# A change to a kernel

A Trainium2 kernel in raw Bass. Each change is traced through the code before it is run; then its result is given, and at the end why.

## The inputs

From the reference program:

~~~python
kernel_name = 'mk_conv_seq_d4_conv_nchw16_77a9bd'
~~~

The reference program's inputs, by name, type and shape:

~~~text
x: float32 [4, 16, 512, 512]
L0_conv_pos_w: float32 [16, 1, 3, 3]
L0_conv_pos_b: float32 [16]
L0_conv_alpha1: float32 [1, 1, 16]
L0_conv_beta1: float32 [1, 1, 16]
L0_conv_color1: float32 [16, 16]
L0_conv_qkv_w: float32 [48, 16]
L0_conv_qkv_b: float32 [48]
L0_conv_proj_w: float32 [16, 16]
L0_conv_proj_b: float32 [16]
L0_conv_alpha2: float32 [1, 1, 16]
L0_conv_beta2: float32 [1, 1, 16]
L0_conv_color2: float32 [16, 16]
L0_conv_fc1_w: float32 [64, 16]
L0_conv_fc1_b: float32 [64]
L0_conv_fc2_w: float32 [16, 64]
L0_conv_fc2_b: float32 [16]
L1_conv_w1: float32 [16, 16, 3, 3]
L1_conv_b1: float32 [16]
L1_conv_w2: float32 [16, 16, 3, 3]
L1_conv_b2: float32 [16]
L2_conv_w1: float32 [16, 16, 3, 3]
L2_conv_b1: float32 [16]
L2_conv_w2: float32 [16, 16, 3, 3]
L2_conv_b2: float32 [16]
L3_conv_w1: float32 [16, 16, 3, 3]
L3_conv_b1: float32 [16]
L3_conv_w2: float32 [16, 16, 3, 3]
L3_conv_b2: float32 [16]
~~~

## The kernel

This version passes the check below. Parts that the changes do not touch are left out, as marked.

~~~python
from contextlib import ExitStack
import concourse.bass as bass
from concourse import mybir
F32 = mybir.dt.float32
ACT = mybir.ActivationFunctionType
ALU = mybir.AluOpType
AX = mybir.AxisListType
P = 128
C = 16
R = 8
TAPS = 3
IMAGES, H, W = 4, 512, 512
BPI = H // R
NB = 4
# ... lines 15 to 18 left out
EDGE = TAPS * 2 * C
# ... lines 20 to 23 left out
def clear_borders(nc, tiles, cleared):
    for tile in tiles:
        for c0 in (0, W):
            nc.gpsimd.memset(tile[:, :, c0:c0 + 2], 0.0).then_inc(cleared, 1)
def load_edges(q, tile, above, below, g, done):
    for tap in range(TAPS):
        for t, src, skip in ((0, above, 0), (1, below, 2)):
            p0 = (tap * 2 + t) * C
            q.dma_start(tile[p0:p0 + C, :, TAPS - 1 - tap:TAPS - 1 - tap + W],
                        src[:, bass.ds(padded(g) + skip, NB), :]).then_inc(done, 16)
EDGE_LOADS = 2 * TAPS
def convolve(nc, out, taps, x, edge, first_wait=None):
# ... lines 36 to 40 left out
    for n in range(NB):
        last = nc.tensor.matmul(out[n][:, :], taps[0:EDGE, TAPS, :], edge[:, n, 1:1 + W], start=False, stop=True)
    return last
def within(t, first, end):
    return not isinstance(t, int) or first <= t < end
# ... lines 46 to 54 left out
def zero_borders(nc, padded_tensors, edge_tensors):
    with ExitStack() as ctx:
        zeros = ctx.enter_context(nc.sbuf_tensor("zeros", [P, IMAGES + 1, W], F32))
# ... lines 58 to 61 left out
        def _(dve):
            nc.vector.memset(zeros[:, :, :], 0.0).then_inc(zeroed, 1)
        @block.sync
        def _(sp):
            sp.wait_ge(zeroed, 1)
            n = 0
            for t in padded_tensors:
                sp.dma_start(t.rearrange("b p x -> p b x")[:, ::BPI + 1, :], zeros[:, :, :]).then_inc(stored, 16)
                n += 1
            for e in edge_tensors:
                for which in range(2):
                    sp.dma_start(e[which].rearrange("b c x -> c b x")[:, ::BPI + 1, :],
                                 zeros[0:C, :, :]).then_inc(stored, 16)
                    n += 1
            sp.wait_ge(stored, 16 * n)
def position_conv(nc, x, taps_d, center_d, bias_d, edges, y):
    with ExitStack() as ctx:
        sb = lambda name, shape: ctx.enter_context(nc.sbuf_tensor(name, shape, F32))
        sem = lambda name: ctx.enter_context(nc.semaphore(name))
        taps = sb("pos_taps", [P, TAPS + 1, P])
# ... lines 82 to 86 left out
        ps = [[ctx.enter_context(nc.psum_tensor(f"pos_ps{s}_{n}", [P, W], F32)) for n in range(NB)] for s in range(2)]
        weights_in, weights_ready, cleared, edges_made = sem("p_win"), sem("p_wready"), sem("p_clear"), sem("p_edges")
        x_in = [sem(f"p_x_in{s}") for s in range(UNROLL)]
        e_in = [sem(f"p_e_in{s}") for s in range(UNROLL)]
        conv_done, y_ready = sem("p_conv"), sem("p_y")
        y_out = [sem(f"p_y_out{s}") for s in range(2)]
        block = ctx.enter_context(nc.Block())
        @block.sync
        def _(sp):
            sp.dma_start(taps[:, :, :], taps_d).then_inc(weights_in, 16)
            sp.dma_start(center[:, :], center_d).then_inc(weights_in, 16)
            sp.dma_start(bias[:, :], bias_d).then_inc(weights_in, 16)
            for which, row in ((0, 0), (1, R - 1)):
                for b in range(IMAGES):
                    at = b * (BPI + 1) + 1
                    sp.dma_start(edges[which, at:at + BPI].rearrange("i c w -> i c w"),
                                 x[b].rearrange("c (i r) w -> r i c w", r=R)[row]).then_inc(edges_made, 16)
            sp.wait_ge(cleared, 2 * 2 * UNROLL)
            def load(t, s, half):
                if isinstance(t, int) and t >= GROUPS:
                    return
                if not isinstance(t, int) or t >= UNROLL:
                    sp.wait_ge(conv_done, t - UNROLL + 1)
                for r in range(R):
                    src = x.rearrange("b c h w -> c b (h w)")
# ... lines 112 to 114 left out
                    sp.dma_start(xt[s][r * C:(r + 1) * C, :, 1:1 + W], win).then_inc(x_in[s], 16)
                if isinstance(t, int) and t == 0:
                    sp.wait_ge(edges_made, 16 * 2 * IMAGES)
# ... lines 118 to 121 left out
        def _(pool):
            clear_borders(nc, xt + et, cleared)
            def store(t, s, half):
                pool.wait_ge(y_ready, (t + 1))
                for r in range(R):
                    dst = y.rearrange("b (c r) w -> r c b w", r=R)[r][:, bass.ds(padded(t) + 1, NB), :]
                    pool.dma_start(dst, yt[s % 2][r * C:(r + 1) * C, :, :]).then_inc(y_out[s % 2], 16)
# ... lines 129 to 132 left out
        def _(dve):
            dve.wait_ge(weights_in, 48)
            nc.vector.tensor_tensor(taps[:, 1, :], taps[:, 1, :], center[:, :], ALU.add).then_inc(weights_ready, 1)
        @block.tensor
        def _(pe):
            pe.wait_ge(weights_ready, 1)
            def conv(t, s, half):
# ... lines 140 to 144 left out
                convolve(nc, ps[s % 2], taps, xt[s], et[s], edge_wait).then_inc(conv_done, 1)
            steps(pe, conv, GROUPS - 1)
        @block.scalar
        def _(act):
            act.wait_ge(weights_in, 48)
            def evacuate(t, s, half):
# ... lines 151 to 153 left out
                for n in range(NB):
                    last = nc.scalar.activation(yt[s % 2][:, n, :], ps[s % 2][n][:, :], ACT.Identity, bias=bias[:, 0:1])
                last.then_inc(y_ready, 1)
            steps(act, evacuate, GROUPS - 1)
def residual_pair(nc, name, taps1_d, taps2_d, b1_d, b2_d, src, src_rows_inner, dst, dst_image, h_edges):
    with ExitStack() as ctx:
        sb = lambda what, shape: ctx.enter_context(nc.sbuf_tensor(f"{name}_{what}", shape, F32))
        sem = lambda what: ctx.enter_context(nc.semaphore(f"{name}_{what}"))
# ... lines 162 to 168 left out
        ps1 = [ctx.enter_context(nc.psum_tensor(f"{name}_ps1_{n}", [P, W], F32)) for n in range(NB)]
        ps2 = [ctx.enter_context(nc.psum_tensor(f"{name}_ps2_{n}", [P, W], F32)) for n in range(NB)]
        weights_in, cleared = sem("weights_in"), sem("cleared")
        x_in, xe_in = [sem(f"x_in{s}") for s in range(UNROLL)], [sem(f"xe_in{s}") for s in range(UNROLL)]
        he_in = [sem(f"he_in{s}") for s in range(2)]
        conv1_done, h_ready, h_edges_out = sem("conv1_done"), sem("h_ready"), sem("h_edges_out")
        conv2_done, y_ready = sem("conv2_done"), sem("y_ready")
        y_out = [sem(f"y_out{s}") for s in range(2)]
# ... lines 177 to 181 left out
        def _(sp):
            for tile, d in ((taps1[:, :, :], taps1_d), (taps2[:, :, :], taps2_d), (b1[:, :], b1_d), (b2[:, :], b2_d)):
                sp.dma_start(tile, d).then_inc(weights_in, 16)
            sp.wait_ge(cleared, CLEARED)
            if src_rows_inner:
                above, below = (src.rearrange("b (c r) w -> r c b w", r=R)[r] for r in (R - 1, 0))
            else:
                above, below = (src.rearrange("b (r c) w -> r c b w", r=R)[r] for r in (R - 1, 0))
            def load(t, s, half):
                if within(t, UNROLL, GROUPS):
                    sp.wait_ge(y_ready, t - UNROLL + 1)
                blocks = bass.ds(padded(t) + 1, NB)
                if src_rows_inner:
                    for r in range(R):
                        sp.dma_start(xt[s][r * C:(r + 1) * C, :, 1:1 + W],
                                     src.rearrange("b (c r) w -> r c b w", r=R)[r][:, blocks, :]).then_inc(x_in[s], 16)
                else:
                    sp.dma_start(xt[s][:, :, 1:1 + W], src[blocks].rearrange("b p w -> p b w")).then_inc(x_in[s], 16)
                load_edges(sp, xe[s], above, below, t, xe_in[s])
            steps(sp, load, GROUPS - 1)
        @block.gpsimd
        def _(pool):
            clear_borders(nc, xt + xe + ht + he, cleared)
            pool.wait_ge(cleared, CLEARED)
            def move(t, s, half):
                if within(t, 0, GROUPS):
                    pool.wait_ge(h_ready, t + 1)
                    for which, p0 in ((0, 0), (1, P - C)):
                        pool.dma_start(h_edges[which].rearrange("b c w -> c b w")[:, bass.ds(padded(t) + 1, NB), :],
                                       ht[s][p0:p0 + C, :, 1:1 + W]).then_inc(h_edges_out, 16)
                if within(t, 1, GROUPS + 1):
                    g, gs = t - 1, (s - 1) % 2
                    pool.wait_ge(h_edges_out, 32 * min(t + 1, GROUPS) if isinstance(t, int) else 32 * (t + 1))
                    if within(t, 3, GROUPS + 1):
# ... lines 216 to 218 left out
                if within(t, 3, GROUPS + 3):
                    g, gs = t - 3, (s - 3) % 2
                    pool.wait_ge(y_ready, t - 2)
                    if dst_image:
                        image = dst.rearrange("b c h w -> c b (h w)")[:, g // GPI, bass.ds(g % GPI * (NB * R * W), NB * R * W)]
# ... lines 224 to 226 left out
                    else:
                        pool.dma_start(dst[bass.ds(padded(g) + 1, NB)].rearrange("b p w -> p b w"),
# ... lines 229 to 233 left out
        def _(pe):
            pe.wait_ge(weights_in, 64)
            def conv(t, s, half):
                if within(t, 0, GROUPS):
                    pe.wait_ge(x_in[s], (t // UNROLL + 1) * 16 * x_loads)
                    if within(t, 1, GROUPS):
# ... lines 240 to 242 left out
                if within(t, LAG, GROUPS + LAG):
                    gs = (s - LAG) % UNROLL
                    pe.wait_ge(h_ready, t - LAG + 1)
                    if within(t, LAG + 1, GROUPS + LAG):
# ... lines 247 to 251 left out
        def _(act):
            act.wait_ge(weights_in, 64)
            act.wait_ge(cleared, CLEARED)
            def hidden(t, s, half):
                act.wait_ge(conv1_done, t + 1)
                if within(t, UNROLL, GROUPS):
                    act.wait_ge(conv2_done, t - UNROLL + 1)
                    act.wait_ge(h_edges_out, 32 * (t - UNROLL + 1))
                for n in range(NB):
                    last = nc.scalar.activation(ht[s][:, n, 1:1 + W], ps1[n][:, :], ACT.Relu, bias=b1[:, 0:1])
                last.then_inc(h_ready, 1)
            steps(act, hidden, GROUPS - 1)
        @block.vector
        def _(dve):
            dve.wait_ge(weights_in, 64)
            dve.wait_ge(cleared, CLEARED)
            def residual(t, s, half):
                if not within(t, LAG, GROUPS + LAG):
# ... lines 270 to 272 left out
                if within(t, LAG + 2, GROUPS + LAG):
                    dve.wait_ge(y_out[gs % 2], (half - 1) * 16 * y_stores)
                for n in range(NB):
                    last = nc.vector.scalar_tensor_tensor(yt[gs % 2][:, n, :], ps2[n][:, :], b2[:, 0:1],
                                                          xt[gs][:, n, 1:1 + W], ALU.add, ALU.add)
                last.then_inc(y_ready, 1)
            steps(dve, residual, GROUPS + LAG - 1)
SB = P // C
WS = 8
TOK = WS * WS
PAIRS = SB // 2
UW = 128
WIN = UW // WS
UPS = W // UW
UNITS = IMAGES * BPI // SB * UPS
HALF = 512
HALVES = 2
HW_ = UW // HALVES
WPH = WIN // HALVES
HEADS, HD = 2, C // 2
HID = 64
# ... lines 294 to 301 stand in the diff
        bank = lambda name: ctx.enter_context(nc.psum_tensor("at_ps_" + name, [P, 512], F32))
        scores, scores_t, weighted, misc = ([bank(f"{n}{i}") for i in range(2)] for n in ("s", "t", "o", "m"))
        w = {name: sb(name, list(d.shape)) for name, d in w_d.items()}
        wqkv = sb("wqkv", [P, 3, P])
        bqkv = sb("bqkv", [P, 3])
        w1, b1 = sb("w1", [P, PAIRS, P]), sb("b1", [P, 1])
# ... lines 308 to 322 stand in the diff
        att_t = [sb(f"att_t{s}", [P, WIN, P]) for s in range(2)]
        z = sb("z", [P, HALVES, HALF])
        hid = sb("hid", [P, HALVES, PAIRS, HALF])
        yt = [sb(f"y{s}", [P, R, UW]) for s in range(2)]
        with ExitStack() as c2:
            sem2 = lambda name: c2.enter_context(nc.semaphore("prep_" + name))
            loaded, scaled, product, copied, cleared = (sem2(n) for n in ("loaded", "scaled", "product", "copied", "cleared"))
            block = c2.enter_context(nc.Block())
            @block.sync
            def _(sp):
                for name, d in w_d.items():
                    sp.dma_start(w[name][tuple(slice(None) for _ in d.shape)], d).then_inc(loaded, 16)
# ... lines 335 to 351 stand in the diff
                                            HD ** -0.5 if i == 0 else 1.0, ALU.mult, ALU.mult).then_inc(scaled, 1)
                dve.wait_ge(product, 1)
                nc.vector.tensor_copy(wqkv[:, :, :], misc[0][:, 0:3 * P].rearrange("p (i c) -> p i c", i=3)).then_inc(copied, 1)
                nc.vector.tensor_tensor(bqkv[:, :], misc[1][:, 0:3], cols[:, 4:7], ALU.add).then_inc(copied, 1)
                dve.wait_ge(copied, 2)
                nc.vector.tensor_scalar(bqkv[:, 0:1], bqkv[:, 0:1], HD ** -0.5, None, ALU.mult).then_inc(copied, 1)
                for p in range(PAIRS):
                    nc.vector.tensor_scalar(scratch[:, p, :], w["fc1"][:, p, :], cols[:, 2:3], None, ALU.mult).then_inc(scaled, 1)
                dve.wait_ge(product, 2)
                nc.vector.tensor_copy(w1[:, :, :], misc[0][:, :].rearrange("p (i c) -> p i c", i=PAIRS)).then_inc(copied, 1)
                nc.vector.tensor_tensor(bproj[:, :], misc[1][:, 3:4], cols[:, 7:8], ALU.add).then_inc(copied, 1)
                dve.wait_ge(copied, 5)
                nc.vector.tensor_tensor(by[:, :], bproj[:, :], cols[:, 9:10], ALU.add).then_inc(copied, 1)
                dve.wait_ge(product, 3)
                nc.vector.tensor_tensor(b1[:, :], misc[1][:, 4:5], cols[:, 8:9], ALU.add).then_inc(copied, 1)
            @block.tensor
            def _(pe):
                pe.wait_ge(loaded, 16 * len(w_d))
                cols = w["cols"]
                for i in range(3):
                    nc.tensor.matmul(misc[1][:, i:i + 1], w["qkv"][:, i, :], cols[:, 1:2], start=True, stop=True)
                pe.wait_ge(scaled, 3)
                for i in range(3):
                    last = nc.tensor.matmul(misc[0][:, i * P:(i + 1) * P], w["color1"][:, :], scratch[:, i, :], start=True, stop=True)
                last.then_inc(product, 1)
                pe.wait_ge(copied, 3)
                pe.wait_ge(scaled, 3 + PAIRS)
                for a in range(2):
                    nc.tensor.matmul(misc[1][:, 3:4], w["proj"][:, a, :], bqkv[:, 2:3], start=(a == 0), stop=(a == 1))
                for p in range(PAIRS):
                    last = nc.tensor.matmul(misc[0][:, p * P:(p + 1) * P], w["color2"][:, :], scratch[:, p, :], start=True, stop=True)
                last.then_inc(product, 1)
# ... lines 384 to 402 stand in the diff
        has_in = lambda u: within(u, 0, UNITS)
        def unit_at(sup, quarter):
            return lambda t: t[bass.ds(sup * SB + sup // (BPI // SB) + 1, SB)].rearrange(
                "b (c r) w -> (b c) r w", r=R)[:, :, bass.ds(quarter * UW, UW)]
        def run(eng, body, lag=0):
            for u in range(4):
                v = max(u - lag, 0)
                body(u, u % 2, unit_at(v // UPS, v % UPS))
            with eng.Fori(2, UNITS // 2) as k:
                m = k - lag // 2
                for s in range(2):
                    body(k * 2 + s, s, unit_at(m // 2, m % 2 * 2 + s))
            for u in range(UNITS, LAST + 1):
                v = u - lag
                body(u, u % 2, unit_at(v // UPS, v % UPS))
        @block.sync
        def _(sp):
            def move(u, s, window):
                if not has_in(u):
                    return
                if within(u, 2, UNITS):
# ... lines 424 to 445 stand in the diff
            def store(u, s, window):
                if has_in(u):
                    pool.wait_ge(x_in[s], (u // 2 + 1) * 16)
                    if within(u, 1, UNITS):
                        pool.wait_ge(v_done, 4 * u)
                    for h in range(HEADS):
                        nc.gpsimd.tensor_tensor(x_twice[:, :, h, :].rearrange("p w (r x) -> p w r x", x=WS),
                                                xt[s][:, :, :].rearrange("p r (w x) -> p w r x", x=WS),
                                                ones[:, :].unsqueeze(2).unsqueeze(3).to_broadcast([P, WIN, R, WS]),
                                                ALU.mult).then_inc(x_copied, 1)
                if has_mlp(u):
# ... lines 457 to 472 stand in the diff
        def columns(t, half):
            return t[:, :, half * HW_:(half + 1) * HW_]
        def by_window(t, half):
            return columns(t, half).rearrange("p r (w x) -> p w r x", x=WS)
# ... lines 477 to 485 stand in the diff
                c = u - 2
                for half in PROJ.get(i, ()):
                    pe.wait_ge(att_t_ready, 4 * c + 4)
                    if half == 1:
                        if has_in(u - 1):
                            pe.wait_ge(v_ready, 4 * u)
                        else:
                            pe.wait_ge(y_ready, HALVES * c)
                    for a in range(2):
                        last = nc.tensor.matmul(misc[half][:, :], w["proj"][:, a, :],
                                                att_t[s][:, half * WPH:(half + 1) * WPH, a * TOK:(a + 1) * TOK],
                                                start=(a == 0), stop=(a == 1))
                    last.then_inc(projected, 1)
                for j in range(FC1_JOBS if i == FC1 else 0):
                    half, p = divmod(j, PAIRS)
                    if j < 2:
                        pe.wait_ge(z_ready, HALVES * c + j + 1)
                    else:
                        pe.wait_ge(hid_ready, FC1_JOBS * c + j - 1)
                    nc.tensor.matmul(misc[j % 2][:, :], w1[:, p, :], z[:, half, :], start=True, stop=True).then_inc(fc1_done, 1)
                if i in FC2:
# ... lines 507 to 514 stand in the diff
                    half, which = divmod(QK[i], 2)
                    if QK[i] == 0:
                        pe.wait_ge(x_in[s], (u // 2 + 1) * 16)
                    if QK[i] > 0:
                        pe.wait_ge(qk_parted, 4 * u + QK[i])
                    elif has_mlp(u):
                        pe.wait_ge(y_ready, HALVES * (u - 2) + 2)
                    elif u == 1:
                        pe.wait_ge(v_ready, 4)
                    nc.tensor.matmul(misc[1][:, :], wqkv[:, which, :], by_window(xt[s], half), start=True, stop=True)\
                        .then_inc(qk_done, 1)
                if i in V:
                    if V[i] == 0:
                        pe.wait_ge(x_copied, HEADS * (u + 1))
                        pe.wait_ge(qk_parted, 4 * u + 4)
                    else:
                        pe.wait_ge(v_ready, 4 * u + V[i])
                    for j in range(4):
                        both = x_twice[:, 4 * V[i] + j, :, :].rearrange("p h n -> p (h n)")
                        last = nc.tensor.matmul(misc[1][:, j * P:(j + 1) * P], both, wqkv[:, 2, :], start=True, stop=True)
                    last.then_inc(v_done, 1)
            def attend(u, s, i):
# ... lines 537 to 563 stand in the diff
                    for p in range(PAIRS):
                        c0 = (j % 2 * PAIRS + p) * 2 * VC
                        last = nc.tensor.matmul(weighted[j // 2 % 2][:, c0:c0 + 2 * VC], probs[j % 3][:, p * P:(p + 1) * P],
                                                vt[s][:, j, 2 * p:2 * p + 2, :], start=True, stop=True)
                    last.then_inc(pv_done, 1)
                j = turn_at(i)
                if j is not None:
                    pe.wait_ge(att_ready, WIN // 2 * b + j + 1)
                    if j > 0 and j % 2 == 0:
                        pe.wait_ge(att_t_ready, 4 * b + j // 2)
                    elif j == 0 and has_mlp(u):
                        pe.wait_ge(y_ready, HALVES * (u - 2) + 1)
                    for n in range(2):
                        last = nc.tensor.transpose(misc[0][:, (j % 2 * 2 + n) * P:(j % 2 * 2 + n + 1) * P],
                                                   att[j % 2][:, n, :], w["eye"][:, :])
                    last.then_inc(att_turned, 1)
# ... lines 580 to 588 left out
        @block.scalar
        def _(act):
            def step(u, s, _):
                for i in range(SLICES):
                    for j in range(FC1_JOBS if i == FC1 and has_mlp(u) else 0):
                        act.wait_ge(fc1_done, FC1_JOBS * (u - 2) + j + 1)
                        if within(u, 3, UNITS + 2) and j % PAIRS == 0:
                            act.wait_ge(fc2_done, HALVES * (u - 3) + j // PAIRS + 1)
                        nc.scalar.activation(hid[:, j // PAIRS, j % PAIRS, :], misc[j % 2][:, :], ACT.Gelu,
                                             bias=b1[:, 0:1]).then_inc(hid_ready, 1)
# ... lines 599 to 607 stand in the diff
                    b, q = u - 1, turned_at(i)
                    if q is not None:
                        act.wait_ge(att_turned, WIN // 2 * b + 2 * q + 2)
                        if q == 0 and within(u, 3, UNITS + 1):
# ... lines 612 to 622 stand in the diff
            def mlp(u, s, i):
                c = u - 2
                for half in PROJ.get(i, ()):
                    dve.wait_ge(projected, HALVES * c + half + 1)
                    if within(u, 3, UNITS + 2) and half == 0:
                        dve.wait_ge(y_ready, HALVES * c)
                    nc.vector.tensor_tensor(
                        z[:, half, :].rearrange("p (r w x) -> p r w x", r=R, x=WS),
                        misc[half][:, :].rearrange("p (w r x) -> p r w x", r=R, x=WS),
                        columns(xt[s], half).rearrange("p r (w x) -> p r w x", x=WS), ALU.add).then_inc(z_ready, 1)
                if i in FC2:
                    half = FC2[i]
                    if half == 0 and within(u, 4, UNITS + 2):
                        dve.wait_ge(y_out[s], (8 * (u - s) - 16) if not isinstance(u, int) else 16 * (u // 2 - 1))
                    dve.wait_ge(fc2_done, HALVES * c + half + 1)
                    nc.vector.scalar_tensor_tensor(
                        columns(yt[s], half), misc[half][:, :].rearrange("p (r x) -> p r x", r=R), by[:, 0:1],
                        z[:, half, :].rearrange("p (r x) -> p r x", r=R), ALU.add, ALU.add).then_inc(y_ready, 1)
# ... lines 641 to 648 stand in the diff
                if i in V:
                    dve.wait_ge(v_done, 4 * u + V[i] + 1)
                    if V[i] == 0 and within(u, 2, UNITS):
                        dve.wait_ge(pv_done, WIN * (u - 1))
                    nc.vector.tensor_tensor(vt[s][:, 4 * V[i]:4 * V[i] + 4, :, 0:C].rearrange("p w g c -> p (w g) c"),
                                            misc[1][:, :].rearrange("p (w c) -> p w c", c=C),
                                            w["head_mask"][:, :].unsqueeze(1).to_broadcast([P, 4 * SB, C]),
                                            ALU.mult).then_inc(v_ready, 1)
            def attend(u, s, i):
# ... lines 658 to 671 stand in the diff
                    tile = weighted[j % 2][:, 0:2 * SB * VC].rearrange("p (g c) -> p g c", c=VC)
                    nc.vector.reciprocal(inv[j % 2][:, :, :], tile[:, :, C:VC]).then_inc(inv_ready, 1)
                    dve.wait_ge(inv_ready, WIN // 2 * b + j + 1)
                    if within(u, 2, UNITS + 1) or j >= 2:
                        dve.wait_ge(att_turned, WIN // 2 * b + j - 1)
                    nc.vector.tensor_tensor(
                        att[j % 2][:, :, :].rearrange("p w (g h d) -> p (w g) h d", h=HEADS, d=HD),
                        tile[:, :, 0:C].rearrange("p g (h d) -> p g h d", h=HEADS),
                        inv[j % 2][:, :, :].unsqueeze(3).to_broadcast([P, 2 * SB, HEADS, HD]),
                        ALU.mult).then_inc(att_ready, 1)
            def step(u, s, _):
                for i in range(SLICES):
                    if has_att(u):
                        attend(u, s, i)
                    if has_mlp(u):
                        mlp(u, s, i)
# ... lines 688 to 694 stand in the diff
    h_edges = [dram(f"edges_h{i}", [2, PB, C, W]) for i in range(3)]
# ... lines 696 to 707 stand in the diff
    from concourse import mybir as _mybir
    from concourse.bass_utils import run_bass_kernel_spmd as _run
    def banded(w):
        t = np.zeros((P, TAPS + 1, P), np.float32)
        for r in range(R):
            cols = slice(r * C, (r + 1) * C)
            for ky in range(3):
                for kx in range(3):
                    r_in, m = r + ky - 1, w[:, :, ky, kx].T
                    if 0 <= r_in < R:
                        t[r_in * C:(r_in + 1) * C, kx, cols] = m
                    else:
                        p0 = (kx * 2 + (r_in == R)) * C
                        t[p0:p0 + C, TAPS, cols] = m
        return t
    a = {k: np.asarray(v) for k, v in inputs.items()}
    depthwise = np.zeros((C, C, 3, 3), np.float32)
    depthwise[np.arange(C), np.arange(C)] = a["L0_conv_pos_w"][:, 0]
    arrays = {"x": np.ascontiguousarray(a["x"]), "pos_taps": banded(depthwise), "eye": np.eye(P, dtype=np.float32),
              "pos_b": np.tile(a["L0_conv_pos_b"], R).reshape(P, 1),
              "taps": np.stack([banded(a[f"L{i}_conv_w{j}"]) for i in (1, 2, 3) for j in (1, 2)]),
              "conv_b": np.stack([np.tile(a[f"L{i}_conv_b{j}"], R).reshape(P, 1) for i in (1, 2, 3) for j in (1, 2)])}
    def diagonal(m, blocks=range(SB)):
        t = np.zeros((P, P), np.float32)
# ... lines 732 to 754 stand in the diff
    nc = _bacc.Bacc("TRN2", target_bir_lowering=False, num_devices=1)
    args = [nc.dram_tensor("in_" + k, arrays[k].shape, _mybir.dt.from_np(arrays[k].dtype), kind="ExternalInput").ap()
            for k in _ORDER]
    args.append(nc.dram_tensor("out", (IMAGES, C, H, W), F32, kind="ExternalOutput").ap())
    program(nc, *args)
    r = _run(nc, [{"in_" + k: v for k, v in arrays.items()}], core_ids=[0])
    return r.results[0]["out"]
~~~

## The check

Each version is built for the chip and then run in the instruction-level simulator with its race detector on. The run must end, and the outputs must be finite and agree with the reference within bounds. A version can fail by a data race, a semaphore race, a deadlock, NaN or inf, wrong values, a read of memory that it has not written, or a refusal by the build. The simulator fills memory that was never written with NaN and refuses most reads of bytes that still belong to an earlier tile. The race detector takes semaphore waits and drains, with what follows from them, as order. Queue order serves between TensorE's matmuls and transposes, except in the row-tile case below; on another engine it does not order a compute instruction's write after an earlier compute instruction's read, whatever the distance. It also counts as data races, when nothing orders them, two engines on one PSUM bank and 32-partition quadrant, reads included; two matmuls from different row tiles of one tiling mode into one bank and quadrant; and two Pool instructions in which different Q7 cores both read or both write the same 16 partitions, the cores being counted from each operand's start partition. A wait on an engine's compute instruction covers its earlier compute instructions. Most reads of SBUF or PSUM bytes last written under another tensor's name are refused, padding included.

## Change 1, to the kernel above

~~~diff
--- before.py
+++ after.py
@@ -294,8 +294,11 @@
 VC = C + HEADS
 PARTS = 3
 KROWS = PARTS * 2 * C
+TOPS = PAIRS * HEADS
+TOP_SCALE = 1024.0
 F16 = mybir.dt.float16
-def attention_mlp(nc, w_d, x, qk_dram, y):
+BF16 = mybir.dt.bfloat16
+def attention_mlp(nc, w_d, x, y):
     with ExitStack() as ctx:
         sb = lambda name, shape, dt=F32: ctx.enter_context(nc.sbuf_tensor("at_" + name, shape, dt))
         sem = lambda name: ctx.enter_context(nc.semaphore("at_" + name))
@@ -308,15 +311,16 @@
         bproj, by = sb("bproj", [P, 1]), sb("by", [P, 1])
         scratch = sb("scratch", [P, PAIRS, P])
         xt = [sb(f"x{s}", [P, R, UW]) for s in range(2)]
-        qk_split = [sb(f"qk{s}", [P, 4, HALVES * HALF], F16) for s in range(2)]
+        qk_split = sb("qk", [P, 4, HALVES * HALF], F16)
         q_sided = sb("q_sided", [P, 2, WIN, 2, TOK], F16)
+        k_headed = sb("k_headed", [P, 2, WIN, HEADS, TOK], F16)
         ones = sb("ones", [P, WIN])
         x_twice = sb("x_twice", [P, WIN, HEADS, TOK])
-        qs = [sb(f"qs{s}", [KROWS, PAIRS, WIN * 2 * TOK], F16) for s in range(2)]
-        ks = [sb(f"ks{s}", [KROWS, HEADS, PAIRS, HALVES * HALF], F16) for s in range(2)]
+        qs = [sb(f"qs{s}", [KROWS + TOPS, PAIRS, WIN * 2 * TOK], F16) for s in range(2)]
+        ks = [sb(f"ks{s}", [KROWS + TOPS, PAIRS, WIN, HEADS * TOK], F16) for s in range(2)]
         vt = [sb(f"v{s}", [P, WIN, SB, VC]) for s in range(2)]
-        top = [sb(f"max{i}", [P, PAIRS * HEADS]) for i in range(2)]
-        shifted = [sb(f"shifted{i}", [P, 512]) for i in range(2)]
+        top = [sb(f"max{i}", [P, PAIRS * HEADS], BF16) for i in range(2)]
+        eye16 = sb("eye16", [P, P], BF16)
         probs = [sb(f"probs{i}", [P, 512]) for i in range(3)]
         inv = [sb(f"inv{i}", [P, 2 * SB, HEADS]) for i in range(2)]
         att = [sb(f"att{i}", [P, 2, P]) for i in range(2)]
@@ -335,17 +339,22 @@
             @block.gpsimd
             def _(pool):
                 nc.gpsimd.memset(ones[:, :], 1.0).then_inc(cleared, 1)
-                for t in ks:
-                    nc.gpsimd.memset(t[:, :, :, :], 0.0).then_inc(cleared, 1)
                 for t in vt:
                     nc.gpsimd.memset(t[:, :, :, :], 0.0).then_inc(cleared, 1)
-                pool.wait_ge(cleared, 5)
+                pool.wait_ge(cleared, 3)
                 for t in vt:
                     for h in range(HEADS):
                         nc.gpsimd.memset(t[h * TOK:(h + 1) * TOK, :, :, C + h:C + h + 1], 1.0).then_inc(cleared, 1)
             @block.vector
             def _(dve):
                 dve.wait_ge(loaded, 16 * len(w_d))
+                nc.vector.tensor_copy(eye16[:, :], w["eye"][:, :])
+                for t in ks:
+                    for p in range(PAIRS):
+                        nc.vector.tensor_copy(
+                            t[KROWS:, p, :, :].rearrange("k w (h n) -> k w h n", h=HEADS),
+                            w["top_rows"][KROWS:KROWS + TOPS, p, :].unsqueeze(1).unsqueeze(3).to_broadcast(
+                                [TOPS, WIN, HEADS, TOK]))
                 cols = w["cols"]
                 for i in range(3):
                     nc.vector.tensor_scalar(scratch[:, i, :], w["qkv"][:, i, :], cols[:, 0:1],
@@ -384,19 +393,18 @@
                 pe.wait_ge(copied, 5)
                 nc.tensor.matmul(misc[1][:, 4:5], w["fc1"][:, 0, :], cols[:, 3:4], start=True, stop=False)
                 nc.tensor.matmul(misc[1][:, 4:5], w1[:, 0, :], bproj[:, 0:1], start=False, stop=True).then_inc(product, 1)
-        x_copied, q_sided_ready = sem("x_copied"), sem("q_sided_ready")
+        x_copied, placed_ready = sem("x_copied"), sem("placed_ready")
         x_in = [sem(f"x_in{s}") for s in range(2)]
-        qk_parted, qk_out = sem("qk_parted"), sem("qk_out")
+        qk_parted = sem("qk_parted")
         qk_in = [sem(f"qk_in{s}") for s in range(2)]
-        projected, qk_done, v_done, s_done, t_done, pv_done, att_turned = (sem(n) for n in (
-            "projected", "qk_done", "v_done", "s_done", "t_done", "pv_done", "att_turned"))
-        qk_high, v_ready, max_ready, shifted_ready, probs_ready, inv_ready, att_ready, att_t_ready = (sem(n) for n in (
-            "qk_high", "v_ready", "max_ready", "shifted_ready", "probs_ready", "inv_ready", "att_ready", "att_t_ready"))
+        projected, qk_done, v_done, s_done, top_turned, t_done, pv_done, att_turned = (sem(n) for n in (
+            "projected", "qk_done", "v_done", "s_done", "top_turned", "t_done", "pv_done", "att_turned"))
+        qk_high, v_ready, max_ready, top_placed, probs_ready, inv_ready, att_ready, att_t_ready = (sem(n) for n in (
+            "qk_high", "v_ready", "max_ready", "top_placed", "probs_ready", "inv_ready", "att_ready", "att_t_ready"))
         z_ready, fc1_done, hid_ready, fc2_done, y_ready = (sem(n) for n in ("z_ready", "fc1_done", "hid_ready", "fc2_done", "y_ready"))
         y_out = [sem(f"y_out{s}") for s in range(2)]
         block = ctx.enter_context(nc.Block())
-        QK_LOADS = PARTS * (1 + 2 * HEADS)
-        QN, KN = WIN * 2 * TOK, HALVES * HALF
+        QK_MOVES = PARTS * PAIRS * 2
         LAST = UNITS + 1
         has_mlp = lambda u: within(u, 2, UNITS + 2)
         has_att = lambda u: within(u, 1, UNITS + 1)
@@ -424,22 +432,16 @@
                     sp.wait_ge(z_ready, HALVES * (u - 1))
                 sp.dma_start(xt[s][:, :, :], window(x)).then_inc(x_in[s], 16)
                 if within(u, 2, UNITS):
-                    sp.wait_ge(s_done, WIN * (u - 1))
-                sp.wait_ge(qk_parted, 4 * u + 4)
-                sp.dma_start(qk_dram[s][:, 2 * QN:], qk_split[s][:, 2:4, :].rearrange("p i n -> p (i n)")).then_inc(qk_out, 16)
-                sp.wait_ge(q_sided_ready, 4 * u + 4)
-                sp.dma_start(qk_dram[s][:, 0:2 * QN], q_sided[:, :, :, :, :].rearrange("p i w a n -> p (i w a n)")).then_inc(qk_out, 16)
-                sp.wait_ge(qk_out, 32 * (u + 1))
-                sides = qk_dram[s].rearrange("(p a c) n -> a c p n", a=2, c=C)
-                pair = qk_dram[s].rearrange("(p q) n -> q p n", q=2 * C)
-                for part in range(PARTS):
-                    iq, ik = int(part == 1), int(part == 2)
-                    sp.dma_start(qs[s][part * 2 * C:(part + 1) * 2 * C, :, :], pair[:, :, iq * QN:(iq + 1) * QN]).then_inc(qk_in[s], 16)
-                    for side in range(2):
-                        for h in range(HEADS):
-                            row = (part * 2 + side) * C + h * HD
-                            sp.dma_start(ks[s][row:row + HD, h, :, :], sides[side][h * HD:(h + 1) * HD, :,
-                                         2 * QN + ik * KN:2 * QN + (ik + 1) * KN]).then_inc(qk_in[s], 16)
+                    sp.wait_ge(t_done, WIN * (u - 1))
+                for which, src, dst in ((1, k_headed, ks[s]), (0, q_sided, qs[s])):
+                    sp.wait_ge(placed_ready, 8 * u + 8 - 4 * which)
+                    for part in range(PARTS):
+                        low = int(part == 1 + which)
+                        for p in range(PAIRS):
+                            stack = dst[part * 2 * C:(part + 1) * 2 * C, p]
+                            sp.dma_start(stack.rearrange("k w n -> k (w n)") if which else stack,
+                                         src[p * 2 * C:(p + 1) * 2 * C, low, :, :, :].rearrange("p w a n -> p (w a n)"))\
+                                .then_inc(qk_in[s], 16)
             run(sp, move)
         @block.gpsimd
         def _(pool):
@@ -457,16 +459,19 @@
                     pool.wait_ge(y_ready, HALVES * (u - 1))
                     pool.dma_start(window(y), yt[s][:, :, :]).then_inc(y_out[s], 16)
                 if has_in(u):
-                    pool.wait_ge(qk_parted, 4 * u + 3)
-                    if within(u, 1, UNITS):
-                        pool.wait_ge(qk_out, 32 * u)
-                    for part in range(2):
-                        for side in range(2):
-                            nc.gpsimd.tensor_tensor(q_sided[:, part, :, side, :],
-                                                    qk_split[s][:, part, :].rearrange("p (w n) -> p w n", n=TOK),
-                                                    w["sides"][:, side:side + 1].unsqueeze(2).to_broadcast([P, WIN, TOK]),
-                                                    ALU.mult)\
-                                .then_inc(q_sided_ready, 1)
+                    pool.wait_ge(qk_parted, 4 * u + 4)
+                    if within(u, 2, UNITS):
+                        pool.wait_ge(qk_in[1 - s], 8 * QK_MOVES * (u - s) + s * 16 * QK_MOVES if not isinstance(u, int)
+                                     else 16 * QK_MOVES * ((u + 1) // 2))
+                    elif u == 1:
+                        pool.wait_ge(qk_in[0], 16 * QK_MOVES)
+                    for which, dst, marks in ((1, k_headed, w["key_heads"]), (0, q_sided, w["sides"])):
+                        for part in range(2):
+                            for copy in range(2):
+                                nc.gpsimd.tensor_tensor(dst[:, part, :, copy, :],
+                                                        qk_split[:, 2 * which + part, :].rearrange("p (w n) -> p w n", n=TOK),
+                                                        marks[:, copy:copy + 1].unsqueeze(2).to_broadcast([P, WIN, TOK]),
+                                                        ALU.mult).then_inc(placed_ready, 1)
             run(pool, store, lag=2)
             for s in range(2):
                 pool.wait_ge(y_out[s], 16 * UNITS // 2)
@@ -477,9 +482,9 @@
         SLICES = WIN + 8
         PROJ, FC1, FC2, QK, V = {1: (0, 1)}, 2, {4: 0, 5: 1}, {6: 0, 7: 1, 8: 2, 9: 3}, {11: 0, 13: 1, 15: 2, 17: 3}
         FC1_JOBS = HALVES * PAIRS
-        turn_at = lambda i: (i - 7) // 2 if i >= 7 and i % 2 == 1 and (i - 7) // 2 < WIN // 2 else None
-        turned_at = lambda i: (i - 9) // 4 if i >= 9 and i % 4 == 1 else None
-        normalize_at = lambda i: (i - 5) // 2 if i >= 5 and i % 2 == 1 and (i - 5) // 2 < WIN // 2 else None
+        turn_at = lambda i: (i - 8) // 2 if i >= 8 and i % 2 == 0 and (i - 8) // 2 < WIN // 2 else None
+        turned_at = lambda i: (i - 11) // 4 if i >= 11 and i % 4 == 3 else None
+        normalize_at = lambda i: (i - 6) // 2 if i >= 6 and i % 2 == 0 and (i - 6) // 2 < WIN // 2 else None
         @block.tensor
         def _(pe):
             def mlp(u, s, i):
@@ -507,8 +512,8 @@
                     half = FC2[i]
                     pe.wait_ge(hid_ready, FC1_JOBS * c + FC1_JOBS - 1 + half)
                     for p in range(PAIRS):
-                        last = nc.tensor.matmul(misc[half][:, :], w["fc2"][:, p, :], hid[:, half, p, :],
-                                                start=(p == 0), stop=(p == PAIRS - 1))
+                        last = nc.tensor.matmul(misc[half][p * 2 * C:(p + 1) * 2 * C, :], w["fc2"][:, :],
+                                                hid[:, half, p, :], start=True, stop=True)
                     last.then_inc(fc2_done, 1)
             def project(u, s, i):
                 if i in QK:
@@ -537,27 +542,32 @@
                 b = u - 1
                 s = 1 - s
                 if i == 0:
-                    pe.wait_ge(qk_in[s], (b // 2 + 1) * 16 * QK_LOADS if isinstance(u, int) else
-                               (8 * QK_LOADS * (b - s) + 16 * QK_LOADS))
+                    pe.wait_ge(qk_in[s], (b // 2 + 1) * 16 * QK_MOVES if isinstance(u, int) else
+                               (8 * QK_MOVES * (b - s) + 16 * QK_MOVES))
                     pe.wait_ge(v_ready, 4 * b + 4)
                 if i < WIN:
                     if within(u, 2, UNITS + 1) or i >= 2:
-                        pe.wait_ge(shifted_ready, WIN * b + i - 1)
+                        pe.wait_ge(top_placed, WIN * b + i - 1)
                     for p in range(PAIRS):
-                        last = nc.tensor.matmul(scores[i % 2][:, p * P:(p + 1) * P], qs[s][:, p, i * P:(i + 1) * P],
-                                                ks[s][:, :, p, i * TOK:(i + 1) * TOK], start=True, stop=True)
+                        last = nc.tensor.matmul(scores[i % 2][:, p * P:(p + 1) * P], qs[s][0:KROWS, p, i * P:(i + 1) * P],
+                                                ks[s][0:KROWS, p, i, :], start=True, stop=True)
                     last.then_inc(s_done, 1)
                 if 1 <= i < WIN + 1:
                     j = i - 1
-                    pe.wait_ge(shifted_ready, WIN * b + j + 1)
+                    pe.wait_ge(max_ready, WIN * b + j + 1)
+                    nc.tensor.matmul(scores[j % 2][KROWS:KROWS + TOPS, 0:P], top[j % 2][:, :],
+                                     eye16[:, :], start=True, stop=True).then_inc(top_turned, 1)
+                if 2 <= i < WIN + 2:
+                    j = i - 2
+                    pe.wait_ge(top_placed, WIN * b + j + 1)
                     if within(u, 2, UNITS + 1) or j >= 2:
                         pe.wait_ge(probs_ready, WIN * b + j - 1)
                     for p in range(PAIRS):
-                        last = nc.tensor.transpose(scores_t[j % 2][:, p * P:(p + 1) * P],
-                                                   shifted[j % 2][:, p * P:(p + 1) * P], w["eye"][:, :])
+                        last = nc.tensor.matmul(scores_t[j % 2][:, p * P:(p + 1) * P], ks[s][:, p, j, :],
+                                                qs[s][:, p, j * P:(j + 1) * P], start=True, stop=True)
                     last.then_inc(t_done, 1)
-                if 3 <= i < WIN + 3:
-                    j = i - 3
+                if 4 <= i < WIN + 4:
+                    j = i - 4
                     pe.wait_ge(probs_ready, WIN * b + j + 1)
                     if j % 2 == 0 and (within(u, 2, UNITS + 1) or j >= 4):
                         pe.wait_ge(att_ready, WIN // 2 * b + j // 2 - 1)
@@ -599,9 +609,9 @@
                     if i in QK and has_in(u):
                         half, which = divmod(QK[i], 2)
                         act.wait_ge(qk_done, 4 * u + QK[i] + 1)
-                        if QK[i] == 0 and within(u, 2, UNITS):
-                            act.wait_ge(qk_out, 32 * (u - 1))
-                        nc.scalar.activation(qk_split[s][:, 2 * which, half * HALF:(half + 1) * HALF], misc[1][:, :],
+                        if QK[i] == 0 and within(u, 1, UNITS):
+                            act.wait_ge(placed_ready, 8 * u)
+                        nc.scalar.activation(qk_split[:, 2 * which, half * HALF:(half + 1) * HALF], misc[1][:, :],
                                              ACT.Identity, bias=bqkv[:, which:which + 1]).then_inc(qk_high, 1)
                     if not has_att(u):
                         continue
@@ -612,11 +622,18 @@
                             act.wait_ge(projected, HALVES * (u - 2))
                         nc.scalar.copy(att_t[1 - s][:, 4 * q:4 * q + 4, :], misc[0][:, :].rearrange(
                             "p (w n) -> p w n", w=4)).then_inc(att_t_ready, 1)
-                    if i < WIN:
-                        act.wait_ge(t_done, WIN * b + i + 1)
-                        if within(u, 2, UNITS + 1) or i >= 3:
-                            act.wait_ge(pv_done, WIN * b + i - 2)
-                        nc.scalar.activation(probs[i % 3][:, :], scores_t[i % 2][:, :], ACT.Exp).then_inc(probs_ready, 1)
+                    if 1 <= i < WIN + 1:
+                        j = i - 1
+                        act.wait_ge(top_turned, WIN * b + j + 1)
+                        nc.scalar.activation(qs[1 - s][KROWS:, :, j * P:(j + 1) * P],
+                                             scores[j % 2][KROWS:KROWS + TOPS, 0:P].unsqueeze(1).to_broadcast(
+                                                 [TOPS, PAIRS, P]), ACT.Copy, scale=1 / TOP_SCALE).then_inc(top_placed, 1)
+                    if 2 <= i < WIN + 2:
+                        j = i - 2
+                        act.wait_ge(t_done, WIN * b + j + 1)
+                        if within(u, 2, UNITS + 1) or j >= 3:
+                            act.wait_ge(pv_done, WIN * b + j - 2)
+                        nc.scalar.activation(probs[j % 3][:, :], scores_t[j % 2][:, :], ACT.Exp).then_inc(probs_ready, 1)
             run(act, step)
         @block.vector
         def _(dve):
@@ -641,8 +658,8 @@
             def project(u, s, i):
                 if i in QK:
                     half, which = divmod(QK[i], 2)
-                    high = qk_split[s][:, 2 * which, half * HALF:(half + 1) * HALF]
-                    low = qk_split[s][:, 2 * which + 1, half * HALF:(half + 1) * HALF]
+                    high = qk_split[:, 2 * which, half * HALF:(half + 1) * HALF]
+                    low = qk_split[:, 2 * which + 1, half * HALF:(half + 1) * HALF]
                     dve.wait_ge(qk_high, 4 * u + QK[i] + 1)
                     nc.vector.scalar_tensor_tensor(low, misc[1][:, :], bqkv[:, which:which + 1], high,
                                                    ALU.add, ALU.subtract).then_inc(qk_parted, 1)
@@ -658,14 +675,10 @@
                 b = u - 1
                 if i < WIN:
                     dve.wait_ge(s_done, WIN * b + i + 1)
-                    tile = scores[i % 2][:, :].rearrange("p (k m) -> p k m", m=TOK)
-                    nc.vector.tensor_reduce(top[i % 2][:, :], tile, AX.X, ALU.max).then_inc(max_ready, 1)
-                    dve.wait_ge(max_ready, WIN * b + i + 1)
                     if within(u, 2, UNITS + 1) or i >= 2:
-                        dve.wait_ge(t_done, WIN * b + i - 1)
-                    nc.vector.tensor_tensor(shifted[i % 2][:, :].rearrange("p (k m) -> p k m", m=TOK), tile,
-                                            top[i % 2][:, :].unsqueeze(2).to_broadcast([P, PAIRS * HEADS, TOK]),
-                                            ALU.subtract).then_inc(shifted_ready, 1)
+                        dve.wait_ge(top_turned, WIN * b + i - 1)
+                    nc.vector.tensor_reduce(top[i % 2][:, :], scores[i % 2][:, :].rearrange("p (k m) -> p k m", m=TOK),
+                                            AX.X, ALU.max).then_inc(max_ready, 1)
                 j = normalize_at(i)
                 if j is not None:
                     dve.wait_ge(pv_done, WIN * b + 2 * j + 2)
@@ -688,7 +701,8 @@
                     if has_in(u):
                         project(u, s, i)
             run(dve, step)
-def program(nc, x, pos_taps, eye, pos_b, taps, conv_b, color1, qkv, proj, color2, fc1, fc2, cols, head_mask, sides, out):
+def program(nc, x, pos_taps, eye, pos_b, taps, conv_b, color1, qkv, proj, color2, fc1, fc2, cols, head_mask, sides,
+            key_heads, top_rows, out):
     dram = lambda name, shape, dt=F32: nc.dram_tensor(name, shape, dt, kind="Internal").ap()
     y = [dram(f"y{i}", [PB, P, W]) for i in range(4)]
     edges_x = dram("edges_x", [2, PB, C, W])
@@ -696,12 +710,13 @@
     zero_borders(nc, y, [edges_x] + h_edges)
     position_conv(nc, x, pos_taps, eye, pos_b, edges_x, y[0])
     attention_mlp(nc, dict(color1=color1, qkv=qkv, proj=proj, color2=color2, fc1=fc1, fc2=fc2, cols=cols,
-                           head_mask=head_mask, sides=sides, eye=eye), y[0], dram("qk", [2, P, 6 * HALVES * HALF], F16), y[1])
+                           head_mask=head_mask, sides=sides, key_heads=key_heads, top_rows=top_rows, eye=eye),
+                  y[0], y[1])
     for i in range(3):
         residual_pair(nc, f"layer{i + 1}", taps[2 * i], taps[2 * i + 1], conv_b[2 * i], conv_b[2 * i + 1],
                       y[i + 1], i == 0, out if i == 2 else y[i + 2], i == 2, h_edges[i])
 _ORDER = ["x", "pos_taps", "eye", "pos_b", "taps", "conv_b", "color1", "qkv", "proj", "color2", "fc1", "fc2", "cols",
-          "head_mask", "sides"]
+          "head_mask", "sides", "key_heads", "top_rows"]
 def kernel(**inputs):
     import numpy as np
     import concourse.bacc as _bacc
@@ -732,23 +747,27 @@
         for g in blocks:
             t[g * C:(g + 1) * C, g * C:(g + 1) * C] = m
         return t
-    fc1, fc2 = np.zeros((P, PAIRS, P), np.float32), np.zeros((P, PAIRS, P), np.float32)
+    fc1, fc2 = np.zeros((P, PAIRS, P), np.float32), np.zeros((P, 2 * C), np.float32)
+    for side in range(2):
+        fc2[side * HID:(side + 1) * HID, side * C:(side + 1) * C] = a["L0_conv_fc2_w"].T
     for p in range(PAIRS):
         for side in range(2):
             g = 2 * p + side
             fc1[g * C:(g + 1) * C, p, side * HID:(side + 1) * HID] = a["L0_conv_fc1_w"].T
-            fc2[side * HID:(side + 1) * HID, p, g * C:(g + 1) * C] = a["L0_conv_fc2_w"].T
     qkv_w, qkv_b = a["L0_conv_qkv_w"], a["L0_conv_qkv_b"]
     column = lambda v: np.tile(v.reshape(-1), P // v.size)
     mask = np.zeros((P, C), np.float32)
     for h in range(HEADS):
         mask[h * TOK:(h + 1) * TOK, h * HD:(h + 1) * HD] = 1.0
+    top_rows = np.zeros((P, PAIRS, HEADS), np.float32)
+    top_rows[KROWS + np.arange(PAIRS * HEADS)] = -TOP_SCALE * np.eye(PAIRS * HEADS).reshape(-1, PAIRS, HEADS)
     arrays.update(
         color1=diagonal(a["L0_conv_color1"]), color2=diagonal(a["L0_conv_color2"]),
         qkv=np.stack([diagonal(qkv_w[i * C:(i + 1) * C].T) for i in range(3)], axis=1),
         proj=np.stack([diagonal(a["L0_conv_proj_w"].T, range(side, SB, 2)) for side in range(2)], axis=1),
         fc1=fc1, fc2=fc2, head_mask=mask,
         sides=np.repeat(np.tile(np.eye(2, dtype=np.float32), (PAIRS, 1)), C, axis=0),
+        key_heads=np.repeat(np.tile(np.eye(HEADS, dtype=np.float32), (SB, 1)), HD, axis=0), top_rows=top_rows,
         cols=np.stack([column(v) for v in (
             a["L0_conv_alpha1"], a["L0_conv_beta1"], a["L0_conv_alpha2"], a["L0_conv_beta2"],
             qkv_b[0:C], qkv_b[C:2 * C], qkv_b[2 * C:], a["L0_conv_proj_b"], a["L0_conv_fc1_b"], a["L0_conv_fc2_b"])], axis=1))
~~~

### Trace

1. The diff, in order.
- Constants: TOPS = 4·2 = 8, TOP_SCALE 1024, BF16. The `qk_dram` argument goes.
- Tiles: `qk_split` becomes one buffer and `k_headed` is new. `qs`/`ks` get 104 partitions, and `ks` is laid out [104, 4, 16, 128]. `top` becomes BF16, `eye16` is new and `shifted` goes.
- Prep: the `ks` memsets go and the `cleared` wait drops from 5 to 3. DVE writes `eye16` and `ks[96:104]`.
- Semaphores: `placed_ready`, `top_turned` and `top_placed` replace `q_sided_ready`, `qk_out` and `shifted_ready`. QK_MOVES = 24.
- sync: 24 SBUF-to-SBUF moves per unit. Pool: eight placements per unit.
- Slice maps: turn 8+2j, turned 11+4q, normalize 6+2j.
- PE: FC2 on column tiles; a turn of `top`; scores_t by matmul; PV at i-4.
- ACT: the `top_placed` write, and exp at i-2. DVE: only the max.
- Host: `fc2` is [128, 32]; `key_heads` and `top_rows` are new.

2. Space, in bytes per partition: weights 6424; derived weights and scratch 5656; xt, qk, q_sided, k_headed, x_twice and yt 8192 each = 49152; qs and ks 65536; vt 18432; probs 6144; att 2048; att_t 16384; z 4096; hid 16384; ones, top, eye16 and inv 608. The sum is 190864, about 186 KiB, against 208 usable.

3. Does prep still cover every byte? `cleared` gets 1 + 2 = 3 before the wait of 3. `ks` rows 0:96 were zeroed before, because only one head's rows were loaded. Now each move carries all 32 rows of a pair for both head copies, zeros included through `key_heads`. With 3 parts × 4 pairs, rows 0:96 are full before `qk_in` is met. Rows 96:104 come from `top_rows[96:104, p, :]`: [8,2] broadcast to [8,16,2,64], and the output view has the same shape. `eye16` and these rows carry no increment of their own, but PE later waits on `max_ready` from the same DVE, and a wait on an engine's compute instruction covers its earlier compute instructions.

4. Layout of the placed rows. `key_heads` row r has head (r//8)%2, which matches channel h·HD+d. `sides` has (r//16)%2. `low = int(part == 1 + which)` gives k low at part 2 and q low at part 1, the same as the removed `ik` and `iq`. The `k_headed` order (w, h, n) flattens into the `ks` order (w, h·64+n). All moves keep partitions in dim 0.

5. Can Pool overwrite `k_headed` under a move? At u=1 it waits `qk_in[0]` ≥ 384, which is 24·16. At symbolic u=2 (s=0) it waits `qk_in[1]` ≥ 8·24·2 = 384, unit 1 exactly. At u=3 (s=1) it waits `qk_in[0]` ≥ 192·2+384 = 768, units 0 and 2. The integer branch at u=127 needs 384·64, units 0, 2, ..., 126; none is missing. The next increments on that semaphore need Pool's own later placements, so no foreign increment can meet the wait.

6. Single `qk_split`. ACT at QK 0 waits `placed_ready` ≥ 8u, all eight Pool reads of each unit through u-1. Pool had waited `qk_parted` 4(u-1)+4, so DVE's reads of `high` are ordered as well. DVE's write to `low` follows `qk_high`, hence the same wait. sync waits 8u+4 for keys and 8u+8 for queries; Pool issues the four key placements first, so the numbers fit.

7. Reuse of `qs` and `ks`. sync waits `t_done` ≥ 16(u-1), the last scores_t matmul of unit u-2, and the score matmuls precede it on PE. The removed `s_done` wait would not cover the new reader; this one does. ACT writes rows 96:104 only, and moves write 0:96. ACT's rewrite of slice j waits `top_turned` 16b+j+1, a PE instruction later than unit b-2's reads.

8. The scores bank. Scores i=0, 1 of unit 0 have no earlier user. DVE reads bank j%2; the turn waits `max_ready` 16b+j+1 and writes [96:104, 0:128] there; ACT reads it after `top_turned`; scores j+2 wait `top_placed` 16b+j+1. At i=0 of b=1 the wait is 15, covering j=14 in bank 0; at i=1 it is 16. No two engines share a bank and quadrant unordered. `top[i%2]` is rewritten after `top_turned` 16b+i-1, which is turn i-2.

9. Is the turn legal and right? `top` [128,8] bf16 is stationary and `eye16` [128,128] moving, giving [8,128] fp32 at start partition 96. The Trainium skill's TensorE tiling part lets an output start at 0/32/64/96 as its column tile. Both operands start at partition 0 with K=128, so there is only one row tile. ACT's view is [8,4,128] on both sides, scaled by 1/1024 to fp16. Row 96+k of `ks` is -1024 only where 2p+h = k, so the product is minus top[query, 2p+h]. bf16 rounding of the maximum, or an fp16 subnormal, only changes a shift common to one query's keys, and softmax cancels it. Output partitions (h, m) and columns query match the old transposes.

10. FC2. Output rows p·32+side·16+c equal the old g·C+c. Four `start=True` matmuls land in one bank but four quadrants; the Trainium skill's PSUM part limits the clear to quadrants written, so none harms another, and nothing accumulates. The DVE read waits `fc2_done` from the last.

11. Deadlock over slices, 24 per unit. PE slice i needs top_placed(i-2), made at ACT slice i-1, and max(i-1), at DVE slice i-1. PV(i-4) needs exp at ACT slice i-2. Its bank needs normalize (i-8)/2, at DVE slice i-2. Turn j at 8+2j needs normalize at 6+2j, and for even j above 0 the copy at 7+2j. The copy q at 11+4q needs turn 2q+1 at 10+4q. The last ones are turn 22, copy 23, PV 19, normalize 20. All precede their consumers.

12. Deadlock over units. ACT at u, slice 6, needs Pool's unit u-1, which needs `qk_parted` of step u-1 and the moves of u-2. Those need `t_done` 16(u-3), already past. The order of calls inside a PE slice is in omitted lines; the waits above mostly point to earlier slices, so nothing rests on it.

13. Probs reuse across units: exp j=0 waits `pv_done` 16b-2 while PV 15 of the previous unit reads `probs[0]`. It also waits `t_done` 16b+1, a PE instruction after that PV in queue order, so the read is covered.

14. Builder rules: `tensor_reduce` now writes bf16. With ALU.max it selects a value and does not sum, but the Trainium skill does not say how the builder judges it. ACT writes fp16 into SBUF, not PSUM. The other operands are ordinary.

15. Weighing: no failure was found. The riskiest access is the turn into `scores[j%2]`, closed by `pe.wait_ge(max_ready, WIN * b + j + 1)` before it and `pe.wait_ge(top_placed, WIN * b + i - 1)` after it. What remains is a refusal over the bf16 reduce. The forecast is a pass.

Verdict before the run: it passes the check (chance of passing: 82 in 100).

### Result

The version passed the check.

## Why change 1 passed

A near version failed with a data race:

~~~text
PsumBankConflict: PSUM bank conflict (core 0): Activation READ(at_ps_o0) and the earlier PE WRITE(at_ps_o0) both use PSUM bank 4, partitions 96-127, and nothing orders them: the earlier instruction is PE instruction #1111 and engine Activation is only synchronized with PE instructions through #1103.
Prior Instruction I-1640 :  PE Matmult out=[dt.float32@at_ps_o0_set+252:[[512, 128], [1, 36]]] in=[dt.float32@at_v0_set+252:[[2304, 128], [1, 36]], dt.float32@at_probs1_set+384:[[512, 128], [1, 128]]] start_tensor_calc=True stop_tensor_calc=True tile_size=(128, 128) tile_position=(0, 0)  update:S[at_pv_done]++1
[cut]
~~~

From that version to this one:

~~~diff
--- before.py
+++ after.py
@@ -481,5 +481,4 @@
             return columns(t, half).rearrange("p r (w x) -> p w r x", x=WS)
         SLICES = WIN + 8
-        TOP0 = 2 * SB * VC
         PROJ, FC1, FC2, QK, V = {1: (0, 1)}, 2, {4: 0, 5: 1}, {6: 0, 7: 1, 8: 2, 9: 3}, {11: 0, 13: 1, 15: 2, 17: 3}
         FC1_JOBS = HALVES * PAIRS
@@ -549,5 +548,5 @@
                 if i < WIN:
                     if within(u, 2, UNITS + 1) or i >= 2:
-                        pe.wait_ge(max_ready, WIN * b + i - 1)
+                        pe.wait_ge(top_placed, WIN * b + i - 1)
                     for p in range(PAIRS):
                         last = nc.tensor.matmul(scores[i % 2][:, p * P:(p + 1) * P], qs[s][0:KROWS, p, i * P:(i + 1) * P],
@@ -557,7 +556,5 @@
                     j = i - 1
                     pe.wait_ge(max_ready, WIN * b + j + 1)
-                    if within(u, 2, UNITS + 1) or j >= 2:
-                        pe.wait_ge(top_placed, WIN * b + j - 1)
-                    nc.tensor.matmul(weighted[j % 2][KROWS:KROWS + TOPS, TOP0:TOP0 + P], top[j % 2][:, :],
+                    nc.tensor.matmul(scores[j % 2][KROWS:KROWS + TOPS, 0:P], top[j % 2][:, :],
                                      eye16[:, :], start=True, stop=True).then_inc(top_turned, 1)
                 if 2 <= i < WIN + 2:
@@ -630,5 +627,5 @@
                         act.wait_ge(top_turned, WIN * b + j + 1)
                         nc.scalar.activation(qs[1 - s][KROWS:, :, j * P:(j + 1) * P],
-                                             weighted[j % 2][KROWS:KROWS + TOPS, TOP0:TOP0 + P].unsqueeze(1).to_broadcast(
+                                             scores[j % 2][KROWS:KROWS + TOPS, 0:P].unsqueeze(1).to_broadcast(
                                                  [TOPS, PAIRS, P]), ACT.Copy, scale=1 / TOP_SCALE).then_inc(top_placed, 1)
                     if 2 <= i < WIN + 2:
~~~

The easiest place to break is the small turn of `top`. PE writes it to PSUM, ACT reads it, and nothing else may enter that bank and quadrant meanwhile.

Here the turn goes to `scores[j % 2]`, partitions 96-103, after `pe.wait_ge(max_ready, WIN * b + j + 1)`, so the DVE reduce has finished. The next PE writes to that bank are the scores of slice j+2. They wait `pe.wait_ge(top_placed, WIN * b + i - 1)`, which at i = j+2 is 16b+j+1, ACT's read of turn j.

The near version put the turn into `weighted[j % 2]`, columns 288-415. PV also writes those banks, and its `probs_ready` and `att_ready` waits do not cover ACT's turn read. The named matmul (`at_v0` offset 252, `at_probs1`, output offset 252) is PV j=1, p=3, issued in slice 5. In the printed code turn 4 is also in slice 5, ahead of that PV, and its target was `weighted[0]`, so the ACT read is likely the one of turn 4. `top_turned` synchronizes ACT only through the turn, not the later PV.

The deciding rule, in the check, the message and the PSUM page, is that two engines on one bank and 32-partition quadrant must be ordered, even at disjoint columns.

On a chip. No chip run of this version is shown, and a pass in the simulator leaves that open.

The trace in hindsight. Step 8 decided it, by following turn, ACT read and the scores of j+2 through `max_ready` and `top_placed`.

Step 5 is false in "At symbolic u=2" and "The integer branch at u=127". `for u in range(4)` makes 2 and 3 integers, and `eng.Fori(2, UNITS // 2)` makes 4 to 127 symbolic. The values stand: 384·(3//2) = 384 at u=2, 384·2 = 768 at u=3, and 192·126 + 384 = 24576 = 384·64 at u=127.

Step 12 left the call order inside a slice open, saying the waits "mostly" point back. The pass settles that for deadlock, and settles the doubt of step 14: the build accepts the bf16 max reduce.

To carry over. When a small matmul result is put into a PSUM bank that already has another use, find the next PE write to that bank and quadrant, whatever its columns, and check that it and the other engine's read of the result are ordered.
